# A change to a kernel

A Trainium2 kernel in raw Bass. Each change is traced through the code before it is run; then its result is given, and at the end why.

## The inputs

From the reference program:

~~~python
kernel_name = 'mk_decoder_preln_d2_seqx_r8_6fa470'
~~~

The reference program's inputs, by name, type and shape:

~~~text
x: float32 [16, 64, 128]
ctx_768: float32 [16, 64, 96]
mask_BxS2_bk0: bool [16, 64]
L0_attn_qkv_kernel: float32 [128, 384]
L0_attn_qkv_bias: float32 [1, 384]
L0_xattn_Wq: float32 [128, 128]
L0_xattn_bq: float32 [128]
L0_xattn_Wk: float32 [96, 128]
L0_xattn_bk: float32 [128]
L0_xattn_Wv: float32 [96, 128]
L0_xattn_bv: float32 [128]
L0_ffn_gate_w: float32 [8, 128]
L0_ffn_w1: float32 [8, 128, 128]
L0_ffn_b1: float32 [8, 128]
L0_ffn_w2: float32 [8, 128, 128]
L0_ffn_b2: float32 [8, 128]
L0_ffn_w3: float32 [8, 128, 128]
L0_ffn_b3: float32 [8, 128]
L0_ffn_sw1: float32 [128, 128]
L0_ffn_sb1: float32 [128]
L0_ffn_sw2: float32 [128, 128]
L0_ffn_sb2: float32 [128]
L0_ffn_sw3: float32 [128, 128]
L0_ffn_sb3: float32 [128]
L1_attn_A: float32 [32, 32]
L1_attn_B: float32 [32, 128]
L1_attn_C: float32 [128, 32]
L1_attn_gamma: float32 [128]
L1_attn_beta: float32 [128]
L1_xattn_W_q: float32 [128, 512]
L1_xattn_W_k: float32 [96, 512]
L1_xattn_W_v: float32 [96, 512]
L1_xattn_W_o: float32 [512, 128]
L1_xattn_b_o: float32 [128]
L1_ffn_Wg: float32 [128, 8]
L1_ffn_W1: float32 [8, 128, 256]
L1_ffn_W2: float32 [8, 256, 128]
~~~

## The kernel

This version passes the check below. Parts that the changes do not touch are left out, as marked.

~~~python
import concourse.bass as bass
from concourse import mybir
from contextlib import ExitStack
def decoder_kernel(nc: bass.Bass, w, out):
    fp32 = mybir.dt.float32
    bf16 = mybir.dt.bfloat16
    int32 = mybir.dt.int32
    uint8 = mybir.dt.uint8
    ALU = mybir.AluOpType
    ACT = mybir.ActivationFunctionType
    AX = mybir.AxisListType
    B, S, D = w["x"].shape
    DC = w["ctx_768"].shape[2]
    P = 128
    NT = B * S // P
    N = B * S
    HALF = N // 2
    EPS = 1e-5
    CH, HD = 16, 8
    GT = S // CH
    NPAIR = S // (2 * GT)
    VW = 2 * HD + 1
    VN = 2 * VW
    ATTN_SCALE = 1.0 / (2.0 * D) ** 0.5
# ... lines 25 to 27 left out
    NHP = H1 // 2
# ... lines 29 to 31 left out
    CAP = N // E1
    NS = 32
    BQ = P // NS
    ROUNDS = 6
    CLAMP = 1.0e6
    BITS, STEP = 30, 2
    NC = 2 ** STEP - 1
    HT = NT // 2
    HB = B // 2
    ctx = ExitStack()
    with ctx:
        def sb(name, shape, dt=fp32):
            return ctx.enter_context(nc.sbuf_tensor(name, shape, dt))
        def sem(name):
            return ctx.enter_context(nc.semaphore(name))
        def per_row(ap, n):
            return ap.unsqueeze(2).broadcast_to([ap.shape[0], ap.shape[1], n])
        def per_col(ap, n):
            return ap.unsqueeze(1).broadcast_to([ap.shape[0], n, ap.shape[1]])
        bank = [ctx.enter_context(nc.psum_tensor(f"bank{i}", [P, 512], fp32)) for i in range(8)]
        X = sb("X", [P, NT, D])
        XN = sb("XN", [P, NT, D])
        XT = sb("XT", [P, N])
# ... lines 55 to 57 left out
        CTX = sb("CTX", [P, NT, DC])
        CTXT = sb("CTXT", [DC, N])
        ident = sb("ident", [P, P])
        perm = sb("perm", [P, P], bf16)
        causal = sb("causal", [P, NPAIR, S], bf16)
# ... lines 63 to 80 left out
        BT = sb("BT", [P, NS])
        CT = sb("CT", [P, BQ, D])
# ... lines 83 to 95 left out
        KH = Wb[:, 0:N].rearrange("p (c n t) -> p n c t", c=CH, t=GT)
        VH = Wb[:, N:2 * N].rearrange("p (c n t) -> p n c t", c=CH, t=GT)
        QA = Wb[:, 2 * N:4 * N].rearrange("p (n g a) -> p n g a", g=2, a=S)
# ... lines 99 to 101 left out
        CTXTM = maskf[0:DC, :]
        QKVT = sb("QKVT", [P, 3, N])
        big = sb("big", [P, 16 * N])
        VD = big[:, 0:2 * N].rearrange("p (n r a) -> p n r a", r=2, a=S)
        KB = big[:, 8 * N:].rearrange("p (a n k) -> p a n k", a=NPAIR, k=S)
# ... lines 107 to 110 left out
        QH = V2[:, :, :].rearrange("p c s -> p (c s)").rearrange("p (c n t) -> p n c t", c=CH, t=GT)
        VB = B * NPAIR * VW
        VP = VB
# ... lines 114 to 117 left out
        OT = sb("OT", [P, N])
# ... lines 119 to 122 left out
        PTs = sb("PTs", [P, 2, 512])
# ... lines 124 to 149 left out
        ST = sb("ST", [P, 2, 2, S])
        GA = QKVT[:, 2, :].rearrange("p (t d) -> p t d", d=D)
        GB = XN[:, :, :]
        nanm = QKVT[:, 1, :].bitcast(int32).rearrange("p (t d) -> p t d", d=D)
        qkv_d = [nc.dram_tensor(f"{name}_scratch", [P, N], fp32).ap() for name in ("q", "k", "v")]
        o_d = nc.dram_tensor("o_scratch", [2, P, HALF], fp32).ap()
        def pair_of(name):
            return [sem(f"{name}_a"), sem(f"{name}_b")]
# ... lines 158 to 176 left out
        c_misc = sem("c_misc")
        v_step = sem("v_step")
# ... lines 179 to 207 left out
        vb_act = sem("vb_act")
# ... lines 209 to 213 left out
        a_trc = sem("a_trc")
        a_pv = sem("a_pv")
        a_norm = sem("a_norm")
# ... lines 217 to 264 left out
        r_psum = sem("r_psum")
        r_sub = sem("r_sub")
        r_exp = sem("r_exp")
        r_hit = sem("r_hit")
        r_cnt = sem("r_cnt")
        r_eq = sem("r_eq")
        r_pre = sem("r_pre")
        m_up = sem("m_up")
        m_gelu = sem("m_gelu")
        m_down = sem("m_down")
        m_ys = sem("m_ys")
        m_done = sem("m_done")
        st_out = sem("st_out")
        block = ctx.enter_context(nc.Block())
        def half(h):
            return slice(h * HALF, (h + 1) * HALF)
        def tiles(h):
            return slice(h * HT, (h + 1) * HT)
        def kv_bank(j):
            return 2 + j % 4 if j < 8 else j % 4
        SEARCH = BITS // STEP
        @block.sync
        def _(sp):
            def tokens(ap):
                return ap.rearrange("b s d -> (b s) d").rearrange("(t p) d -> p t d", p=P)
            for h in range(2):
                sp.dma_start(X[:, tiles(h), :], tokens(w["x"])[:, tiles(h), :]).then_inc(ld_x[h], 16)
            sp.dma_start(Wqkv[:, :], w["L0_attn_qkv_kernel"]).then_inc(ld_qkv, 16)
            sp.dma_start(vecs[0:3, :].rearrange("s (c e) -> s c e", e=HD),
                         w["L0_attn_qkv_bias"].rearrange("o (c s e) -> (o s) c e", s=3, e=HD)).then_inc(ld_vecs, 16)
            for row, name in ((3, "L0_xattn_bq"), (4, "L0_xattn_bk"), (13, "L0_ffn_sb1"), (22, "L0_ffn_sb3")):
                sp.dma_start(vecs[row:row + 1, :], w[name].unsqueeze(0)).then_inc(ld_vecs, 16)
            for row, name in ((5, "L0_ffn_b1"), (14, "L0_ffn_b3"), (23, "L0_ffn_gate_w")):
                sp.dma_start(vecs[row:row + 8, :], w[name]).then_inc(ld_vecs, 16)
            sp.dma_start(CTX[:, :, :], tokens(w["ctx_768"])).then_inc(ld_ctx, 16)
            sp.dma_start(Wk0[:, :], w["L0_xattn_Wk"]).then_inc(ld_x0, 16)
            sp.dma_start(Wv0[:, :], w["L0_xattn_Wv"]).then_inc(ld_x0, 16)
            sp.dma_start(Wq0[:, :], w["L0_xattn_Wq"]).then_inc(ld_x0, 16)
            def by_head(s):
                return qkv_d[s].rearrange("(c e) (h x) -> e h c x", e=HD, x=S).rearrange("e h c x -> (e h) c x")
            for s, copied, stored in ((1, k_copied, st_k), (0, q_copied, st_q), (2, v_copied, st_v)):
                sp.wait_ge(copied, 2)
                sp.dma_start(qkv_d[s], QKVT[:, s, :]).then_inc(stored, 16)
            for s, stored, dst, loaded in ((1, st_k, Wb[:, 0:N], ld_kh),
                                           (0, st_q, V2[:, :, :].rearrange("p c s -> p (c s)"), ld_qh),
                                           (2, st_v, Wb[:, N:2 * N], ld_vh)):
                sp.wait_ge(stored, 16)
                sp.dma_start(dst.rearrange("p (c x) -> p c x", x=S), by_head(s)).then_inc(loaded, 16)
            for h in range(2):
                sp.wait_ge(o_act[h], 1)
# ... lines 315 to 332 left out
        def _(pool):
# ... lines 334 to 336 left out
            nc.gpsimd.affine_select(out=ident[:, :], in_=ident[:, :], compare_op=ALU.not_equal, fill=1.0, base=0,
                                    pattern=[[-1, P]], channel_multiplier=1).then_inc(c_ident, 1)
            nc.gpsimd.memset(Apow[:, 0, 0, :], 0.0).then_inc(c_azero, 1)
            nc.gpsimd.memset(att[:, 0:VP], 0.0).then_inc(c_fill, 1)
            nc.gpsimd.memset(CT[:, :, :], 0.0).then_inc(c_fill, 1)
            nc.gpsimd.memset(causal[:, :, :], 0.0).then_inc(c_fill, 1)
            pool.wait_ge(xn_ready[1], HT)
            pool.dma_start(bv0[:, :], w["L0_xattn_bv"].partition_broadcast(P)).then_inc(ld_bv, 16)
            pool.dma_start(masku[:, :], w["mask_BxS2_bk0"].rearrange("b s -> (b s)").partition_broadcast(P)
                           ).then_inc(ld_mask, 16)
            nc.gpsimd.memset(trib[:, :], 1.0).then_inc(c_fill, 1)
            nc.gpsimd.iota(jconst[:, :, :], pattern=[[1, NC], [0, E1]], base=1, channel_multiplier=0).then_inc(c_misc, 1)
            nc.gpsimd.memset(onesb[:, :], 1.0).then_inc(c_misc, 1)
            pool.wait_ge(c_ident, 1)
            nc.gpsimd.tensor_copy(perm[:, :].rearrange("k (g c t) -> k g c t", g=2, c=CH),
                                  ident[:, :].rearrange("k (g t c) -> k g c t", g=2, c=CH)).then_inc(c_misc, 1)
            for e in range(E0):
                nc.gpsimd.memset(em8[:, :, e], float(e - E0)).then_inc(c_misc, 1)
            nc.gpsimd.memset(comb[:, :, E0], 1.0).then_inc(c_misc, 1)
            pool.wait_ge(c_fill, 4)
            for g2 in range(2):
                pool.wait_ge(c_misc, 4 + E0 + g2)
                part = causal[g2 * S:(g2 + 1) * S, :, :]
                nc.gpsimd.affine_select(out=part, in_=part, compare_op=ALU.is_ge, fill=-1.0e38, base=0,
                                        pattern=[[0, NPAIR], [-1, S]], channel_multiplier=1).then_inc(c_misc, 1)
            pool.wait_ge(c_misc, 4 + E0 + 2)
            nc.gpsimd.affine_select(out=trib[:, :], in_=trib[:, :], compare_op=ALU.is_gt, fill=0.0, base=0,
                                    pattern=[[1, P]], channel_multiplier=-1).then_inc(c_misc, 1)
            for p2 in range(2):
                pool.wait_ge(c_misc, 4 + E0 + 3 + p2)
                nc.gpsimd.memset(Vb[p2 * S:(p2 + 1) * S, :, :, p2, 2 * HD], 1.0).then_inc(c_misc, 1)
            pool.wait_ge(c_misc, 4 + E0 + 2 + 1 + 2)
            pool.wait_ge(c_heads, 1)
            pool.wait_ge(ld_kh, 16)
            nc.gpsimd.tensor_scalar(KB[:, NPAIR - 1, :, :].rearrange("p n (c t) -> p n c t", t=GT), KH,
                                    pairs[:, NPAIR - 1:NPAIR], None, ALU.mult).then_inc(kb_pool, 1)
            pool.wait_ge(kb_pool, 1)
            pool.wait_ge(ld_vh, 16)
            nc.gpsimd.tensor_copy(VD[:, :, 0, :].rearrange("p n (c t) -> p n c t", t=GT), VH).then_inc(vd_pool, 1)
            pool.wait_ge(vd_pool, 1)
            for dst, name, one in ((W1a, "L0_ffn_w1", "L0_ffn_sw1"), (W3a, "L0_ffn_w3", "L0_ffn_sw3"),
                                   (W2a, "L0_ffn_w2", "L0_ffn_sw2")):
                pool.dma_start(dst[:, 0:E0, :], w[name].rearrange("e d f -> d e f")).then_inc(ld_f0, 16)
                pool.dma_start(dst[:, E0, :], w[one]).then_inc(ld_f0, 16)
            pool.dma_start(b2a[0:E0, :], w["L0_ffn_b2"]).then_inc(ld_f0, 16)
            pool.dma_start(b2a[E0:E0 + 1, :], w["L0_ffn_sb2"].unsqueeze(0)).then_inc(ld_f0, 16)
# ... lines 383 to 385 left out
            pool.dma_start(Wo1[:, :, :], w["L1_xattn_W_o"].rearrange("(h p) d -> p h d", p=P)).then_inc(ld_x1, 16)
            for dst, name in ((gamma, "L1_attn_gamma"), (beta, "L1_attn_beta"), (bo, "L1_xattn_b_o")):
                pool.dma_start(dst[:, :], w[name].partition_broadcast(P)).then_inc(ld_rows, 16)
            pool.dma_start(Wg[:, :], w["L1_ffn_Wg"]).then_inc(ld_rows, 16)
            for h in range(2):
# ... lines 391 to 409 left out
        C_MISC = 4 + E0 + 2 + 1 + 2
        @block.tensor
        def _(pe):
            mm = nc.tensor.matmul
            def transpose_xn(n, h, b):
                pe.wait_ge(xn_ready[h], HT * (n + 1))
                if n == 2 and h == 1:
                    pe.wait_ge(g_combc[0], 1)
                if n == 3 and h == 0:
                    pe.wait_ge(g_combc[1], 1)
                for t in range(HT):
                    last = nc.tensor.transpose(bank[b][:, t * P:(t + 1) * P], XN[:, h * HT + t, :], ident[:, :])
                last.then_inc(xt_psum[h], 1)
            pe.wait_ge(c_ident, 1)
            pe.wait_ge(ld_vecs, 128)
            nc.tensor.transpose(bank[4][:, 0:31], vecs[:, :], ident[0:31, 0:31]).then_inc(prep_psum, 1)
            pe.wait_ge(c_wp, 1)
            pe.wait_ge(prep_act, 1)
            for h in range(2):
                transpose_xn(0, h, h)
                pe.wait_ge(xt_ready[h], 1)
                for i, s in enumerate((1, 0, 2)):
                    mm(bank[2 + 3 * h + i][:, :], Wp[:, s, :], XT[:, half(h)], start=True, stop=True
                       ).then_inc(p_psum[h], 1)
            pe.wait_ge(ld_ctx, 16)
            for h in range(2):
                pe.wait_ge(xt_ready[h], 1)
                for t in range(HT):
                    last = nc.tensor.transpose(bank[h][0:DC, t * P:(t + 1) * P], CTX[:, HT * h + t, :], ident[:, :])
                last.then_inc(prep_psum, 1)
            pe.wait_ge(ld_ssm, 144)
            pe.wait_ge(k_copied, 1)
            nc.tensor.transpose(bank[2][:, 0:NS], Bn[:, :], ident[0:NS, 0:NS])
            nc.tensor.transpose(bank[2][:, NS:NS + P], Cn[:, :, :].rearrange("p q n -> p (q n)"), ident[:, :])
            nc.tensor.transpose(bank[2][:, NS + P:NS + 2 * P], Apow[:, 0, 0, :], ident[:, :]).then_inc(prep_psum, 1)
            pe.wait_ge(ld_x0, 48)
            pe.wait_ge(prep_act, 3)
            for h in range(2):
                mm(bank[h][:, :], Wk0[:, :], CTXT[:, half(h)], start=True, stop=True).then_inc(prep_psum, 1)
            pe.wait_ge(q_copied, 2)
            pe.wait_ge(v_copied, 2)
            for h in range(2):
                for t in range(HT):
                    last = mm(bank[6 + h][:, t * P:(t + 1) * P], CTXT[:, (HT * h + t) * P:(HT * h + t + 1) * P],
                              Wv0[:, :], start=True, stop=True)
                last.then_inc(v0_psum, 1)
            def transpose_values(g):
                if g == 0:
                    pe.wait_ge(vd_pool, 1)
                    pe.wait_ge(vd_act, 1)
                if g == 2:
                    pe.wait_ge(v0_ready, 2)
                for i in range(4):
                    last = nc.tensor.transpose(bank[4 + g][:, i * P:(i + 1) * P],
                                               VD[:, 4 * g + i, :, :].rearrange("p r a -> p (r a)"), ident[:, :])
                last.then_inc(v2_psum, 1)
            def scores(n):
                if n == 0:
                    pe.wait_ge(c_misc, C_MISC)
                    pe.wait_ge(prep_act, 5)
                    pe.wait_ge(pow_ready, 1)
                if n >= 3:
                    pe.wait_ge(a_sub, n - 2)
                dst = bank[n % 3]
                mm(dst[:, :], perm[:, :], causal[:, :, :].rearrange("p a (t c) -> p a c t", c=CH), start=True,
                   stop=False)
                if n == 0:
                    pe.wait_ge(kb_dve, 4)
                    pe.wait_ge(kb_act, 3)
                    pe.wait_ge(kb_pool, 1)
                    pe.wait_ge(qa_dve, 2)
                mm(dst[:, :], QA[:, n, :, :].rearrange("p g a -> p (g a)"), KB[:, :, n, :], start=False, stop=True).then_inc(a_scores, 1)
            def transpose_probs(n):
                pe.wait_ge(a_exp, n + 1)
                if n == 1:
                    pe.wait_ge(vb_act, 2)
                if n >= 2:
                    pe.wait_ge(a_trc, n - 1)
                for p4 in range(4):
                    last = nc.tensor.transpose(bank[3 + n % 2][:, p4 * P:(p4 + 1) * P],
                                               Es[:, n % 3, p4 * P:(p4 + 1) * P], ident[:, :])
                last.then_inc(a_tr, 1)
            def weigh_values(n):
                pe.wait_ge(a_trc, n + 1)
                if n == 0:
                    pe.wait_ge(vb_act, 4)
                    pe.wait_ge(vb_dve, 4)
                if n >= 1:
                    pe.wait_ge(a_norm, n)
                for p4 in range(4):
                    first = (4 * n + p4) * 2 * VW
                    last = mm(bank[5][:, p4 * VN:(p4 + 1) * VN],
                              PTs[:, n % 2, p4 * P:(p4 + 1) * P], att[:, first:first + VN], start=True, stop=True)
                last.then_inc(a_pv, 1)
            def outputs_by_feature(h):
                pe.wait_ge(a_norm, HB * (h + 1))
                if h == 0:
                    pe.wait_ge(pow_ready, ROUNDS)
                for pair in range(NPAIR):
                    last = nc.tensor.transpose(bank[(6, 0)[h] + pair // 4][0:S, (pair % 4) * P:(pair % 4 + 1) * P],
                                               Opos[:, h, pair, :, :].rearrange("p e b -> p (e b)"), ident[:, :])
                    if pair % 4 == 3:
                        last.then_inc(o_psum[h], 1)
            def power(r):
                pe.wait_ge(pow_ready, r)
                if r == 1:
                    pe.wait_ge(vb_dve, 4)
                mm(bank[7][:, 0:P], Apow[:, r - 1, 1, :], Apow[:, r - 1, 0, :], start=True, stop=True)
                mm(bank[7][:, P:2 * P], Apow[:, r - 1, 0, :], Apow[:, r - 1, 1, :], start=True, stop=True
                   ).then_inc(pow_psum, 1)
            def outputs_by_token(h):
                pe.wait_ge(ld_o[h], 16)
                if h == 0:
                    pe.wait_ge(o_act[0], 1)
                else:
                    pe.wait_ge(b_added[0], 1)
                for t in range(HT):
                    last = nc.tensor.transpose(bank[6][:, t * P:(t + 1) * P],
                                               OT[:, (h * HT + t) * P:(h * HT + t + 1) * P], ident[:, :])
                last.then_inc(x_psum[h], 1)
            def cross0_q(h):
                pe.wait_ge(xt_ready[h], 2)
                mm(bank[6][:, :], Wq0[:, :], XT[:, half(h)], start=True, stop=True).then_inc(b_q[h], 1)
            def cross0_scores(h):
                pe.wait_ge(b_qc[h], 1)
                pe.wait_ge(prep_act, 5)
                for i in range(HB):
                    u, o, r, b = i // 4, (i // 2) % 2, i % 2, h * HB + i
                    last = mm(bank[6][o * S:(o + 1) * S, (2 * u + r) * S:(2 * u + r + 1) * S],
                              Q0T[:, b * S:(b + 1) * S], K0T[:, b * S:(b + 1) * S], start=True, stop=True)
                last.then_inc(b_scores[h], 1)
            def cross0_transpose(h):
                pe.wait_ge(b_prob[h], 1)
                for u in range(2):
                    last = nc.tensor.transpose(bank[6][:, u * P:(u + 1) * P],
                                               E0s[:, h * HALF + u * P:h * HALF + (u + 1) * P], ident[:, :])
                last.then_inc(b_tr[h], 1)
            def cross0_values(h):
                pe.wait_ge(b_trc[h], 1)
                pe.wait_ge(v0_ready, 2)
                for i in range(HB):
                    u, o, r, t = i // 4, (i // 2) % 2, i % 2, i // 2
                    first = h * HALF + 2 * P + u * P + o * S
                    last = mm(bank[6][r * S:(r + 1) * S, t * P:(t + 1) * P], E0s[r * S:(r + 1) * S, first:first + S],
                              V0[r * S:(r + 1) * S, h * HT + t, :], start=True, stop=True)
                last.then_inc(b_pv[h], 1)
            def gate(h):
                pe.wait_ge(xt_ready[h], 3)
                for t in range(HT):
                    tt = h * HT + t
                    last = mm(bank[7][:, t * E0:(t + 1) * E0], XT[:, tt * P:(tt + 1) * P], cols[:, 23:31],
                              start=True, stop=True)
                last.then_inc(g_psum[h], 1)
            def gate_transpose(h):
                pe.wait_ge(g_comb[h], 1)
                for t in range(HT):
                    last = nc.tensor.transpose(bank[7][0:E0 + 1, t * P:(t + 1) * P], comb[:, h * HT + t, :],
                                               ident[:, :])
                last.then_inc(g_combt[h], 1)
            def up0_first(h, e):
                i = (E0 + 1) * h + e
                if i == 0:
                    pe.wait_ge(ld_f0, 128)
                    pe.wait_ge(o_act[1], 1)
                    pe.wait_ge(o_dve[1], 1)
                    pe.wait_ge(kv_ready, 8)
                if e == 0:
                    pe.wait_ge(xt_ready[h], 3)
                if i >= 2:
                    pe.wait_ge(f_silu, i - 1)
                mm(bank[i % 2][:, :], W1a[:, e, :], XT[:, half(h)], start=True, stop=True).then_inc(f_h1, 1)
            def up0_third(h, e):
                i = (E0 + 1) * h + e
                if i >= 2:
                    pe.wait_ge(f_h, i - 1)
                mm(bank[2 + i % 2][:, :], W3a[:, e, :], XT[:, half(h)], start=True, stop=True).then_inc(f_h3, 1)
            def up0(h, e):
                up0_first(h, e)
                up0_third(h, e)
# ... lines 589 to 618 left out
            def inject(h):
                pe.wait_ge(xt_ready[h], 4)
                for q in range(BQ):
                    first = h * HALF + q * 2 * S
                    last = mm(bank[7][q * NS:(q + 1) * NS, 0:2 * S], BT[:, :], XT[:, first:first + 2 * S],
                              start=True, stop=False, skip_group_check=True)
                last.then_inc(s_psum[h], 1)
            def widen(h, r):
                k = 2 ** r
                pe.wait_ge(s_state[h], r + 1)
                dst = bank[7][:, 0:2 * S].rearrange("p (b s) -> p b s", s=S)[:, :, k:S]
                mm(dst, Apow[:, r, 1, :], ST[:, h, :, 0:S - k], start=False, stop=(r == ROUNDS - 1),
                   skip_group_check=True).then_inc(s_psum[h], 1)
            def read_out(h):
                pe.wait_ge(s_state[h], ROUNDS + 1)
                if h == 1:
                    pe.wait_ge(s_gelu[0], 1)
                mm(bank[6][:, :], ST[:, h, :, :].rearrange("p b s -> p (b s)"),
                   CT[:, :, :].rearrange("p q d -> p (q d)"), start=True, stop=True).then_inc(s_y[h], 1)
            def queries1(h, i):
                if i == 0:
                    pe.wait_ge(xt_ready[h], 5)
                    pe.wait_ge(f_part, 2 * (E0 + 1))
                if i >= 2:
                    pe.wait_ge(c_qc[h], i - 1)
                mm(bank[4 + 2 * h + i % 2][:, :], Wq1[:, i * P:(i + 1) * P], XT[:, half(h)], start=True, stop=True
                   ).then_inc(c_q[h], 1)
# ... lines 646 to 662 left out
            def transpose_probs1(t):
                pe.wait_ge(c_prob, t + 1)
                if t >= 1:
                    pe.wait_ge(c_trc, t)
                for hp in range(NHP):
                    last = nc.tensor.transpose(bank[2][:, hp * P:(hp + 1) * P],
                                               Es[:, t % 3, hp * P:(hp + 1) * P], ident[:, :])
                last.then_inc(c_tr, 1)
# ... lines 671 to 683 left out
            def project_out(t):
                pe.wait_ge(c_otc, 2 * t + 2)
                if t >= 1:
                    pe.wait_ge(c_added, t)
                for hp in range(NHP):
                    last = mm(bank[5][:, 0:D], OTs[:, t % 2, hp, :], Wo1[:, hp, :],
                              start=(hp == 0), stop=(hp == NHP - 1))
                last.then_inc(c_wo, 1)
            def up1(e, f, h):
                i = 4 * e + 2 * h + f
                if e == 0 and f == 0:
                    pe.wait_ge(xt_ready[h], 6)
                if i == 0:
                    pe.wait_ge(c_otc, 2 * NT)
                    pe.wait_ge(ld_f1, 16 * (1 + E1))
                if i >= 4:
                    pe.wait_ge(m_gelu, i - 3)
                mm(bank[i % 4][:, :], W1b[:, e, f * P:(f + 1) * P], XT[:, half(h)], start=True, stop=True
                   ).then_inc(m_up, 1)
            def down1(e, h):
                pe.wait_ge(m_gelu, 4 * e + 2 * h + 2)
                if e == 0:
                    pe.wait_ge(c_added, NT)
                else:
                    pe.wait_ge(m_ys, 2 * (e - 1) + h + 1)
                for t in range(HT):
                    tile = slice((HT * h + t) * P, (HT * h + t + 1) * P)
                    for f in range(F1):
                        last = mm(bank[4 + h][:, t * P:(t + 1) * P], hid[:, e % 2, f, tile], W2b[:, e, f, :],
                                  start=(f == 0), stop=(f == F1 - 1))
                last.then_inc(m_down, 1)
            def route(h):
                pe.wait_ge(xt_ready[h], 6)
                for t in range(HT):
                    tt = HT * h + t
                    last = mm(bank[7][:, tt * E1:(tt + 1) * E1], XT[:, tt * P:(tt + 1) * P], Wg[:, :],
                              start=True, stop=True)
                last.then_inc(r_psum, 1)
            def count(i):
                pe.wait_ge(r_hit, i + 1)
                mm(bank[6][:, 0:NC * E1 * NT], onesb[:, :], hit[:, :, :].rearrange("p a t -> p (a t)"),
                   start=True, stop=True).then_inc(r_cnt, 1)
            def count_next(rounds):
                i = next(rounds, None)
                if i is not None:
                    count(i)
                if i == SEARCH:
                    prefix()
            def prefix():
                pe.wait_ge(r_eq, 1)
                mm(bank[7][:, 0:NT * E1], trib[:, :], eqb[:, :, :].rearrange("p t e -> p (t e)"),
                   start=True, stop=False, skip_group_check=True)
                for t in range(NT - 1):
                    last = mm(bank[7][:, (t + 1) * E1:NT * E1], onesb[:, :], per_col(eqb[:, t, :], NT - 1 - t),
                              start=False, stop=(t == NT - 2), skip_group_check=True)
                last.then_inc(r_pre, 1)
# ... lines 740 to 866 left out
        def _(act):
            AF = nc.scalar.activation
            def copy_xt(n, h, b):
                act.wait_ge(xt_psum[h], n + 1)
                AF(XT[:, half(h)], bank[b][:, :], ACT.Copy).then_inc(xt_ready[h], 1)
            act.wait_ge(c_azero, 1)
            for q in range(BQ):
# ... lines 874 to 878 left out
            AF(Wp[:, :, :].rearrange("d s (c e) -> d c s e", e=HD),
               Wqkv[:, :].rearrange("d (c s e) -> d c s e", s=3, e=HD), ACT.Copy).then_inc(c_wp, 1)
            act.wait_ge(prep_psum, 1)
            AF(cols[:, :], bank[4][:, 0:31], ACT.Copy).then_inc(prep_act, 1)
            copy_xt(0, 0, 0)
            act.wait_ge(prep_act, 1)
            def by_head(bank_i):
                return bank[bank_i][:, :].rearrange("p (n h t) -> p n h t", h=CH, t=GT)
            def head_rows(s, h):
                return QKVT[:, s, :].rearrange("p (h n t) -> p n h t", h=CH, t=GT)[:, h * HB:(h + 1) * HB, :, :]
            act.wait_ge(p_psum[0], 1)
            AF(head_rows(1, 0), by_head(2), ACT.Identity, bias=cols[:, 1:2]).then_inc(k_copied, 1)
# ... lines 891 to 897 left out
            for h in range(2):
                act.wait_ge(prep_psum, 2 + h)
                AF(CTXT[:, half(h)], bank[h][0:DC, :], ACT.Copy).then_inc(prep_act, 1)
            act.wait_ge(prep_psum, 4)
            act.wait_ge(c_fill, 4)
            AF(BT[:, :], bank[2][:, 0:NS], ACT.Copy)
            for q in range(BQ):
                rows = slice(q * NS, (q + 1) * NS)
                AF(CT[rows, q, :], bank[2][rows, NS:NS + P], ACT.Copy)
            AF(Apow[:, 0, 1, :], bank[2][:, NS + P:NS + 2 * P], ACT.Copy).then_inc(pow_ready, 1)
            for h in range(2):
                act.wait_ge(prep_psum, 5 + h)
# ... lines 910 to 912 left out
            for a in range(4, 7):
                AF(KB[:, a, :, :].rearrange("p n (c t) -> p n c t", t=GT), KH, ACT.Copy, scale=pairs[:, a:a + 1]
                   ).then_inc(kb_act, 1)
            act.wait_ge(ld_vh, 16)
            AF(VD[:, :, 1, :].rearrange("p n (c t) -> p n c t", t=GT), VH, ACT.Copy).then_inc(vd_act, 1)
            def value_blocks(g):
                act.wait_ge(v2_psum, g + 1)
                act.wait_ge(c_misc, C_MISC)
                for r in range(2):
                    rows = slice(r * S, (r + 1) * S)
                    for g2 in range(2):
                        last = AF(Vb[rows, 4 * g:4 * g + 4, :, r, g2 * HD:(g2 + 1) * HD],
                                  bank[4 + g][rows, :].rearrange("p (n e q r g) -> p n q r g e", n=4, e=HD, r=2, g=2
                                                                 )[:, :, :, r, g2, :], ACT.Copy)
                    last.then_inc(vb_act, 1)
            def power(r):
                act.wait_ge(pow_psum, r)
                AF(Apow[:, r, :, :], bank[7][:, 0:2 * P].rearrange("p (a n) -> p a n", a=2), ACT.Copy
                   ).then_inc(pow_ready, 1)
            def exponentials(n):
                act.wait_ge(a_sub, n + 1)
                AF(Es[:, n % 3, :], Es[:, n % 3, :], ACT.Exp, scale=ATTN_SCALE).then_inc(a_exp, 1)
            def copy_probs(n):
                act.wait_ge(a_tr, n + 1)
                if n >= 2:
                    act.wait_ge(a_pv, n - 1)
                AF(PTs[:, n % 2, :], bank[3 + n % 2][:, :], ACT.Copy).then_inc(a_trc, 1)
            def outputs_by_feature(h):
                act.wait_ge(o_psum[h], 1)
                if h == 1:
                    act.wait_ge(st_o[0], 16)
                AF(OT2[:, :, 0:S // 2].rearrange("p c (q g t) -> p q g c t", q=4, g=2)[:, :, 0, :, :],
                   bank[(6, 0)[h]][0:S, :].rearrange("p (q g c t) -> p q g c t", q=4, g=2, c=CH)[:, :, 0, :, :], ACT.Copy)
                AF(OT2[:, :, 0:S // 2].rearrange("p c (q g t) -> p q g c t", q=4, g=2)[:, :, 1, :, :],
                   bank[(6, 0)[h]][0:S, :].rearrange("p (q g c t) -> p q g c t", q=4, g=2, c=CH)[:, :, 1, :, :], ACT.Copy
                   ).then_inc(o_act[h], 1)
            def cross0_q(h):
                act.wait_ge(b_q[h], 1)
                AF(Q0T[:, half(h)], bank[6][:, :], ACT.Identity, bias=cols[:, 3:4]).then_inc(b_qc[h], 1)
            def cross0_exp(h):
                act.wait_ge(b_sub[h], 1)
                e = E0s[:, h * HALF:h * HALF + 2 * P]
                AF(e, e, ACT.Exp, scale=XATTN0_SCALE).then_inc(b_exp[h], 1)
            def cross0_copy(h):
                act.wait_ge(b_tr[h], 1)
                AF(E0s[:, h * HALF + 2 * P:(h + 1) * HALF], bank[6][:, 0:2 * P], ACT.Copy).then_inc(b_trc[h], 1)
            def gate_exp(h):
                act.wait_ge(g_sub[h], 1)
                AF(rt[:, 1, tiles(h), :], rt[:, 1, tiles(h), :], ACT.Exp).then_inc(g_exp[h], 1)
            def gate_copy(h):
                act.wait_ge(g_combt[h], 1)
                AF(combT[:, half(h)], bank[7][0:E0 + 1, :], ACT.Copy).then_inc(g_combc[h], 1)
            def silu(h, e):
                i = (E0 + 1) * h + e
                act.wait_ge(f_h1, i + 1)
                if i >= 1:
                    act.wait_ge(f_h, i)
                AF(sil0[:, :], bank[i % 2][:, :], ACT.Silu, bias=cols[:, 5 + e:6 + e]).then_inc(f_silu, 1)
            def weigh0(h, e):
                i = (E0 + 1) * h + e
                act.wait_ge(f_out, i + 1)
                act.wait_ge(g_comb[h], 1)
                if i >= 2:
                    act.wait_ge(f_acc, i - 1)
                for t in range(HT):
                    tt = HT * h + t
                    last = AF(part0[:, i % 2, t, :], bank[4 + i % 2][:, t * P:(t + 1) * P], ACT.Copy,
                              scale=comb[:, tt, e:e + 1])
                last.then_inc(f_part, 1)
            def keys_values1(j):
                h, i = j // 8, (j % 8) // 2
                act.wait_ge(kv_psum, j + 1)
                dst = K1T[:, i, half(h)] if j % 2 == 0 else V1[:, HT * h + i, :]
                AF(dst, bank[kv_bank(j)][:, :], ACT.Copy).then_inc(kv_ready, 1)
            def gelu_states(h):
                act.wait_ge(s_y[h], 1)
                AF(GA[:, tiles(h), :], bank[6][:, :].rearrange("p (t d) -> p t d", d=D), ACT.Gelu
                   ).then_inc(s_gelu[h], 1)
            def queries1(h, i):
                act.wait_ge(c_q[h], i + 1)
                AF(Q1T[:, i, half(h)], bank[4 + 2 * h + i % 2][:, :], ACT.Copy).then_inc(c_qc[h], 1)
            def exponentials1(t):
                act.wait_ge(c_sub, t + 1)
                AF(Es[:, t % 3, :], Es[:, t % 3, :], ACT.Exp, scale=XATTN1_SCALE).then_inc(c_exp, 1)
            def copy_probs1(t):
                act.wait_ge(c_tr, t + 1)
                if t >= 2:
                    act.wait_ge(c_pv, t - 1)
                AF(PTs[:, t % 2, :], bank[2][:, :], ACT.Copy).then_inc(c_trc, 1)
            def copy_values1(t):
                act.wait_ge(c_pv, t + 1)
                if t >= 2:
                    act.wait_ge(c_wo, t - 1)
                for b2 in range(2):
                    AF(OTs[:, t % 2, :, b2 * S:(b2 + 1) * S],
                       bank[3 + b2][:, 0:NHP * S].rearrange("p (h n) -> p h n", n=S), ACT.Copy).then_inc(c_otc, 1)
            def gelu(e, f, h):
                i = 4 * e + 2 * h + f
                act.wait_ge(m_up, i + 1)
                if e >= 2:
                    act.wait_ge(m_down, 2 * (e - 2) + h + 1)
                AF(hid[:, e % 2, f, half(h)], bank[i % 4][:, :], ACT.Gelu).then_inc(m_gelu, 1)
            def copy_ys(e, h):
                act.wait_ge(m_down, 2 * e + h + 1)
                AF(ys[:, e, tiles(h), :], bank[4 + h][:, :].rearrange("p (t d) -> p t d", d=D), ACT.Copy
                   ).then_inc(m_ys, 1)
# ... lines 1019 to 1110 left out
        def _(dve):
            V = nc.vector
            steps = [0]
            def then(ins):
                steps[0] += 1
                ins.then_inc(v_step, 1)
                dve.wait_ge(v_step, steps[0])
            def moments(src, h):
                for t in range(h * HT, (h + 1) * HT):
                    last = V.bn_stats(stats[:, t, :], src[:, t, :])
                then(last)
                for t in range(h * HT, (h + 1) * HT):
                    last = V.bn_aggr(mv[:, t, :], stats[:, t, :])
                then(last)
            def root_guess(h):
                r, var, bits = rs[:, 0, tiles(h)], rs[:, 1, tiles(h)], rs[:, 4, tiles(h)]
                then(V.tensor_scalar(var, mv[:, tiles(h), 1], EPS, None, ALU.add))
                then(V.tensor_scalar(bits.bitcast(int32), var.bitcast(int32), 1, None, ALU.logical_shift_right))
                then(V.tensor_tensor(r.bitcast(int32), magic[:, :], bits.bitcast(int32), ALU.subtract))
            def root_third(h):
                r, var, y2, p = (rs[:, i, tiles(h)] for i in range(4))
                then(V.tensor_tensor(y2, r, r, ALU.mult))
                then(V.tensor_tensor(y2, y2, var, ALU.mult))
                then(V.tensor_scalar(p, y2, 0.375, -1.25, ALU.mult, ALU.add))
                then(V.tensor_tensor(p, p, y2, ALU.mult))
                then(V.scalar_tensor_tensor(r, p, 1.875, r, ALU.add, ALU.mult))
            def root_second(h):
                r, var, y2, p = (rs[:, i, tiles(h)] for i in range(4))
                then(V.tensor_tensor(y2, r, r, ALU.mult))
                then(V.scalar_tensor_tensor(p, y2, -0.5, var, ALU.mult, ALU.mult))
                then(V.scalar_tensor_tensor(r, p, 1.5, r, ALU.add, ALU.mult))
            def root(h):
                root_guess(h)
                root_third(h)
                root_second(h)
            def ln_moments(n, h):
                if n == 3:
                    dve.wait_ge(f_acc, (E0 + 1) * (h + 1))
                moments(X, h)
            def ln_apply(n, h):
                if n >= 1:
                    dve.wait_ge(xt_ready[h], n)
                for t in range(h * HT, (h + 1) * HT):
                    V.tensor_scalar(XN[:, t, :], X[:, t, :], mv[:, t, 0:1], rs[:, 0, t:t + 1], ALU.subtract, ALU.mult
                                    ).then_inc(xn_ready[h], 1)
            def layernorm(n, h):
                ln_moments(n, h)
                root(h)
                ln_apply(n, h)
            def less_max(logits, cut, sub_done):
                then(V.tensor_reduce(rv[:, 0, cut], logits, AX.X, ALU.max))
                V.tensor_tensor(rt[:, 1, cut, :], logits, per_row(rv[:, 0, cut], E0), ALU.subtract).then_inc(sub_done, 1)
            def over_sum(cut, exp_done):
                dve.wait_ge(exp_done, 1)
                then(V.tensor_reduce(rv[:, 1, cut], rt[:, 1, cut, :], AX.X, ALU.add))
                then(V.reciprocal(rv[:, 2, cut], rv[:, 1, cut]))
                then(V.tensor_tensor(rt[:, 0, cut, :], rt[:, 1, cut, :], per_row(rv[:, 2, cut], E0), ALU.mult))
            def first_max(src, one_hot, cut):
                then(V.tensor_reduce(rv[:, 3, cut], src, AX.X, ALU.max))
                then(V.tensor_tensor(rt[:, 2, cut, :], src, per_row(rv[:, 3, cut], E0), ALU.is_equal))
                then(V.tensor_tensor(rt[:, 2, cut, :], rt[:, 2, cut, :], em8[:, cut, :], ALU.mult))
                then(V.tensor_reduce(rv[:, 4, cut], rt[:, 2, cut, :], AX.X, ALU.min))
                then(V.tensor_tensor(one_hot, em8[:, cut, :], per_row(rv[:, 4, cut], E0), ALU.is_equal))
# ... lines 1174 to 1181 left out
            for h in range(2):
                dve.wait_ge(prep_act, 1)
                dve.wait_ge(p_psum[h], 2)
                V.tensor_scalar(QKVT[:, 0, :].rearrange("p (h n t) -> p n h t", h=CH, t=GT)[:, h * HB:(h + 1) * HB, :, :],
                                bank[3 + 3 * h][:, :].rearrange("p (n h t) -> p n h t", h=CH, t=GT),
                                cols[:, 0:1], None, ALU.add).then_inc(q_copied, 1)
            def mask_context():
                dve.wait_ge(ld_mask, 16)
                V.tensor_copy(maskf[:, :], masku[:, :]).then_inc(mask_ready, 1)
                dve.wait_ge(mask_ready, 1)
                V.tensor_scalar(maskrow[:, :], maskf[0:1, :], 1.0, 2.0 ** 127, ALU.subtract, ALU.mult
                                ).then_inc(mask_ready, 1)
                dve.wait_ge(mask_ready, 2)
                dve.wait_ge(prep_act, 3)
                V.tensor_tensor(CTXTM, CTXT[:, :], CTXTM, ALU.mult).then_inc(mask_ready, 1)
# ... lines 1197 to 1204 left out
            for a in range(4):
                V.tensor_scalar(KB[:, a, :, :].rearrange("p n (c t) -> p n c t", t=GT), KH, pairs[:, a:a + 1], None,
                                ALU.mult).then_inc(kb_dve, 1)
            dve.wait_ge(ld_qh, 16)
            for g2 in range(2):
                V.tensor_scalar(QA[:, :, g2, :].rearrange("p n (c t) -> p n c t", t=GT), QH, evens[:, g2:g2 + 1], None,
                                ALU.mult).then_inc(qa_dve, 1)
            def value_blocks(g):
                dve.wait_ge(v2_psum, g + 1)
                dve.wait_ge(c_misc, C_MISC)
                for r in range(2):
                    rows = slice(r * S, (r + 1) * S)
                    for g2 in range(2):
                        last = V.tensor_copy(Vb[rows, 4 * g:4 * g + 4, :, r, g2 * HD:(g2 + 1) * HD],
                                             bank[4 + g][rows, :].rearrange("p (n e q r g) -> p n q r g e", n=4, e=HD, r=2,
                                                                            g=2)[:, :, :, r, g2, :])
                    last.then_inc(vb_dve, 1)
            def normalise(n):
                dve.wait_ge(a_pv, n + 1)
                o = bank[5][:, 0:4 * VN].rearrange("p (q v) -> p q v", q=4)[:, :, 0:2 * VW]
                o = o.rearrange("p q (r v) -> p q r v", r=2)
                then(V.reciprocal(rO[:, n, :].rearrange("p (q r) -> p q r", r=2), o[:, :, :, 2 * HD]))
                inv = rO[:, n, :].rearrange("p (q r) -> p q r", r=2)
                for g2 in range(2):
                    rows = slice(g2 * S, (g2 + 1) * S)
                    last = V.tensor_tensor(
                        Opos[rows, n // HB, :, :, n % HB].rearrange("p (q r) e -> p q r e", r=2),
                        o[rows, :, :, g2 * HD:(g2 + 1) * HD],
                        inv[rows, :, :].unsqueeze(3).broadcast_to([S, 4, 2, HD]), ALU.mult)
                last.then_inc(a_norm, 1)
            def subtract_max(n):
                dve.wait_ge(a_scores, n + 1)
                s = bank[n % 3][:, :].rearrange("p (a s) -> p a s", s=S)
                then(V.tensor_reduce(mx0[:, n, :], s, AX.X, ALU.max))
                if n >= 3:
                    dve.wait_ge(a_tr, n - 2)
                V.tensor_tensor(Es[:, n % 3, :].rearrange("p (a s) -> p a s", s=S), s, per_row(mx0[:, n, :], S),
                                ALU.subtract).then_inc(a_sub, 1)
            def outputs_by_feature(h):
                dve.wait_ge(o_psum[h], 2)
                if h == 1:
                    dve.wait_ge(st_o[0], 16)
                for g2 in range(2):
                    last = V.tensor_copy(
                        OT2[:, :, S // 2:S].rearrange("p c (q g t) -> p q g c t", q=4, g=2)[:, :, g2, :, :],
                        bank[(7, 1)[h]][0:S, :].rearrange("p (q g c t) -> p q g c t", q=4, g=2, c=CH)[:, :, g2, :, :])
                last.then_inc(o_dve[h], 1)
            def add_attention(h):
                dve.wait_ge(x_psum[h], 1)
                then(V.tensor_tensor(X[:, tiles(h), :], bank[6][:, :].rearrange("p (t d) -> p t d", d=D),
                                     X[:, tiles(h), :], ALU.add))
            def cross0_sub(h):
                dve.wait_ge(b_scores[h], 1)
                s = bank[6][:, 0:2 * P].rearrange("p (a s) -> p a s", s=S)
                e = E0s[:, h * HALF:h * HALF + 2 * P].rearrange("p (a s) -> p a s", s=S)
                then(V.tensor_reduce(sm[:, NT + h, 0, 0:4], s, AX.X, ALU.max))
                V.tensor_tensor(e, s, per_row(sm[:, NT + h, 0, 0:4], S), ALU.subtract).then_inc(b_sub[h], 1)
            def cross0_prob(h):
                dve.wait_ge(b_exp[h], 1)
                e = E0s[:, h * HALF:h * HALF + 2 * P].rearrange("p (a s) -> p a s", s=S)
                then(V.tensor_reduce(sm[:, NT + h, 1, 0:4], e, AX.X, ALU.add))
                then(V.reciprocal(sm[:, NT + h, 2, 0:4], sm[:, NT + h, 1, 0:4]))
                V.tensor_tensor(e, e, per_row(sm[:, NT + h, 2, 0:4], S), ALU.mult).then_inc(b_prob[h], 1)
            def cross0_add(h):
                dve.wait_ge(b_pv[h], 1)
                V.tensor_tensor(X[:, tiles(h), :], bank[6][:, :].rearrange("p (t d) -> p t d", d=D),
                                X[:, tiles(h), :], ALU.add).then_inc(b_added[h], 1)
                dve.wait_ge(b_added[h], 1)
            def gate_sub(h):
                dve.wait_ge(g_psum[h], 1)
                less_max(bank[7][:, 0:HT * E0].rearrange("p (t e) -> p t e", e=E0), tiles(h), g_sub[h])
            def gate_first(h):
                cut = tiles(h)
                over_sum(cut, g_exp[h])
                first_max(rt[:, 0, cut, :], rt[:, 3, cut, :], cut)
            def gate_second(h):
                cut = tiles(h)
                then(V.scalar_tensor_tensor(rt[:, 4, cut, :], rt[:, 3, cut, :], -2.0, rt[:, 0, cut, :], ALU.mult, ALU.add))
                first_max(rt[:, 4, cut, :], rt[:, 5, cut, :], cut)
                then(V.tensor_tensor(rt[:, 3, cut, :], rt[:, 3, cut, :], rt[:, 5, cut, :], ALU.add))
                V.tensor_tensor(comb[:, cut, 0:E0], rt[:, 3, cut, :], rt[:, 0, cut, :], ALU.mult).then_inc(g_comb[h], 1)
                dve.wait_ge(g_comb[h], 1)
            def gate0(h, e):
                i = (E0 + 1) * h + e
                dve.wait_ge(f_silu, i + 1)
                dve.wait_ge(f_h3, i + 1)
                if i >= 2:
                    dve.wait_ge(f_out, i - 1)
                V.scalar_tensor_tensor(hid0[:, i % 2, :], bank[2 + i % 2][:, :], cols[:, 14 + e:15 + e],
                                       sil0[:, :], ALU.add, ALU.mult).then_inc(f_h, 1)
            def state(h, r):
                dve.wait_ge(s_psum[h], r + 1)
                V.tensor_copy(ST[:, h, :, :], bank[7][:, 0:2 * S].rearrange("p (b s) -> p b s", s=S)
                              ).then_inc(s_state[h], 1)
            def states_moments(h):
                dve.wait_ge(s_gelu[h], 1)
                moments(GA, h)
            def states_apply(h):
                for t in range(h * HT, (h + 1) * HT):
                    last = V.tensor_scalar(GB[:, t, :], GA[:, t, :], mv[:, t, 0:1], rs[:, 0, t:t + 1], ALU.subtract,
                                           ALU.mult)
                then(last)
            def norm_states(h):
                states_moments(h)
                root(h)
                states_apply(h)
            def affine_states(h):
                cut = tiles(h)
                dve.wait_ge(ld_rows, 64)
                then(V.tensor_tensor(GB[:, cut, :], GB[:, cut, :], per_col(gamma[:, :], HT), ALU.mult))
                then(V.tensor_tensor(GB[:, cut, :], GB[:, cut, :], per_col(beta[:, :], HT), ALU.add))
# ... lines 1316 to 1330 left out
            def subtract_max1(t):
                dve.wait_ge(c_scores, t + 1)
                s = bank[t % 2][:, :].rearrange("p (a s) -> p a s", s=S)
                then(V.tensor_reduce(sm[:, t, 0, :], s, AX.X, ALU.max))
                if t >= 3:
                    dve.wait_ge(c_tr, t - 2)
                V.tensor_tensor(Es[:, t % 3, :].rearrange("p (a s) -> p a s", s=S), s,
                                per_row(sm[:, t, 0, :], S), ALU.subtract).then_inc(c_sub, 1)
            def probs1(t):
                dve.wait_ge(c_exp, t + 1)
                e = Es[:, t % 3, :].rearrange("p (a s) -> p a s", s=S)
                then(V.tensor_reduce(sm[:, t, 1, :], e, AX.X, ALU.add))
                V.reciprocal(sm[:, t, 2, :], sm[:, t, 1, :]).then_inc(c_sum, 1)
            def add1(t):
                dve.wait_ge(bo_added, t // HT + 1)
                dve.wait_ge(c_wo, t + 1)
                V.tensor_tensor(X[:, t, :], bank[5][:, 0:D], X[:, t, :], ALU.add).then_inc(c_added, 1)
                if t % HT == HT - 1:
                    dve.wait_ge(c_added, t + 1)
            def search_bits():
                dve.wait_ge(c_misc, C_MISC)
                for i in range(SEARCH):
                    last = V.tensor_scalar(jshift[:, i, :], jconst[:, :, :].rearrange("p j e -> p (j e)"),
                                           BITS - STEP * (i + 1), None, ALU.logical_shift_left)
                then(last)
# ... lines 1356 to 1404 left out
            def add_expert(e):
                for t in range(NT):
                    if t % HT == 0:
                        dve.wait_ge(m_ys, 2 * e + t // HT + 1)
                    last = V.scalar_tensor_tensor(X[:, t, :], ys[:, e, t, :], rt[:, 9, t, e:e + 1], X[:, t, :],
                                                  ALU.mult, ALU.add)
                    if e == E1 - 1:
                        last.then_inc(m_done, 1)
                if e < E1 - 1:
                    then(last)
# ... lines 1415 to 1550 left out
_NAMES = ["x", "ctx_768", "mask_BxS2_bk0", "L0_attn_qkv_kernel", "L0_attn_qkv_bias", "L0_xattn_Wq", "L0_xattn_bq",
# ... lines 1552 to 1556 left out
def kernel(**inputs):
# ... lines 1558 to 1563 left out
    for name in _NAMES:
        a = np.ascontiguousarray(inputs[name])
        arrays[f"in_{name}"] = a
        w[name] = nc.dram_tensor(f"in_{name}", a.shape, _mybir.dt.from_np(a.dtype), kind="ExternalInput").ap()
    out = nc.dram_tensor("out", arrays["in_x"].shape, _mybir.dt.float32, kind="ExternalOutput").ap()
# ... lines 1569 to 1572 left out
~~~

## The check

Each version is built for the chip and then run in the instruction-level simulator with its race detector on. The run must end, and the outputs must be finite and agree with the reference within bounds. A version can fail by a data race, a semaphore race, a deadlock, NaN or inf, wrong values, a read of memory that it has not written, or a refusal by the build. The simulator fills memory that was never written with NaN and refuses most reads of bytes that still belong to an earlier tile.

## Change 1, to the kernel above

~~~diff
--- before.py
+++ after.py
@@ -356,9 +356,9 @@
             pool.wait_ge(c_fill, 4)
             for g2 in range(2):
                 pool.wait_ge(c_misc, 4 + E0 + g2)
-                part = causal[g2 * S:(g2 + 1) * S, :, :]
+                part = causal[g2 * S:(g2 + 1) * S, :, :].rearrange("p a (c t) -> p a c t", t=GT)
                 nc.gpsimd.affine_select(out=part, in_=part, compare_op=ALU.is_ge, fill=-1.0e38, base=0,
-                                        pattern=[[0, NPAIR], [-1, S]], channel_multiplier=1).then_inc(c_misc, 1)
+                                        pattern=[[0, NPAIR], [-1, CH], [-CH, GT]], channel_multiplier=1).then_inc(c_misc, 1)
             pool.wait_ge(c_misc, 4 + E0 + 2)
             nc.gpsimd.affine_select(out=trib[:, :], in_=trib[:, :], compare_op=ALU.is_gt, fill=0.0, base=0,
                                     pattern=[[1, P]], channel_multiplier=-1).then_inc(c_misc, 1)
@@ -471,8 +471,7 @@
                 if n >= 3:
                     pe.wait_ge(a_sub, n - 2)
                 dst = bank[n % 3]
-                mm(dst[:, :], perm[:, :], causal[:, :, :].rearrange("p a (t c) -> p a c t", c=CH), start=True,
-                   stop=False)
+                mm(dst[:, :], perm[:, :], causal[:, :, :].rearrange("p a k -> p (a k)"), start=True, stop=False)
                 if n == 0:
                     pe.wait_ge(kb_dve, 4)
                     pe.wait_ge(kb_act, 3)
@@ -481,12 +480,10 @@
                 mm(dst[:, :], QA[:, n, :, :].rearrange("p g a -> p (g a)"), KB[:, :, n, :], start=False, stop=True).then_inc(a_scores, 1)
             def transpose_probs(n):
                 pe.wait_ge(a_exp, n + 1)
-                if n == 1:
-                    pe.wait_ge(vb_act, 2)
-                if n >= 2:
-                    pe.wait_ge(a_trc, n - 1)
+                if n >= 1:
+                    pe.wait_ge(a_trc, n)
                 for p4 in range(4):
-                    last = nc.tensor.transpose(bank[3 + n % 2][:, p4 * P:(p4 + 1) * P],
+                    last = nc.tensor.transpose(bank[3][:, p4 * P:(p4 + 1) * P],
                                                Es[:, n % 3, p4 * P:(p4 + 1) * P], ident[:, :])
                 last.then_inc(a_tr, 1)
             def weigh_values(n):
@@ -494,11 +491,11 @@
                 if n == 0:
                     pe.wait_ge(vb_act, 4)
                     pe.wait_ge(vb_dve, 4)
-                if n >= 1:
-                    pe.wait_ge(a_norm, n)
+                if n >= 2:
+                    pe.wait_ge(a_norm, n - 1)
                 for p4 in range(4):
                     first = (4 * n + p4) * 2 * VW
-                    last = mm(bank[5][:, p4 * VN:(p4 + 1) * VN],
+                    last = mm(bank[4 + n % 2][:, p4 * VN:(p4 + 1) * VN],
                               PTs[:, n % 2, p4 * P:(p4 + 1) * P], att[:, first:first + VN], start=True, stop=True)
                 last.then_inc(a_pv, 1)
             def outputs_by_feature(h):
@@ -936,7 +933,7 @@
                 act.wait_ge(a_tr, n + 1)
                 if n >= 2:
                     act.wait_ge(a_pv, n - 1)
-                AF(PTs[:, n % 2, :], bank[3 + n % 2][:, :], ACT.Copy).then_inc(a_trc, 1)
+                AF(PTs[:, n % 2, :], bank[3][:, :], ACT.Copy).then_inc(a_trc, 1)
             def outputs_by_feature(h):
                 act.wait_ge(o_psum[h], 1)
                 if h == 1:
@@ -1221,7 +1218,7 @@
                     last.then_inc(vb_dve, 1)
             def normalise(n):
                 dve.wait_ge(a_pv, n + 1)
-                o = bank[5][:, 0:4 * VN].rearrange("p (q v) -> p q v", q=4)[:, :, 0:2 * VW]
+                o = bank[4 + n % 2][:, 0:4 * VN].rearrange("p (q v) -> p q v", q=4)[:, :, 0:2 * VW]
                 o = o.rearrange("p q (r v) -> p q r v", r=2)
                 then(V.reciprocal(rO[:, n, :].rearrange("p (q r) -> p q r", r=2), o[:, :, :, 2 * HD]))
                 inv = rO[:, n, :].rearrange("p (q r) -> p q r", r=2)
~~~

### Trace

1. The hunks in order.
   - Pool: `causal` (SBUF, bf16) is filled through a view with four dimensions and a three-entry pattern. Semaphore `c_misc` is unchanged.
   - `scores`: the mask operand becomes `causal` flattened, instead of the (t c) to (c t) view. Banks 0 to 2.
   - `transpose_probs`: bank `3 + n % 2` becomes bank 3. The `vb_act` wait goes, and `a_trc` ≥ n-1 from n=2 becomes ≥ n from n=1.
   - `weigh_values`: bank 5 becomes `4 + n % 2`. `a_norm` ≥ n from n=1 becomes ≥ n-1 from n=2.
   - `copy_probs`: reads bank 3.
   - `normalise`: reads bank `4 + n % 2`.

2. Sizes. The bank width and the `HALF` copies give HALF=512 and N=1024. Two halves of `causal` cover 128 partitions, so S=64 and B=16. Then GT=4, NPAIR=8, NT=8, HB=8, VW=17, VN=34. The new view of `part` is [64, 8, 16, 4], and the pattern counts are 8, 16, 4. They match dimension for dimension.

3. Does the mask hold the same numbers in the new order? Before, element k of a row was kept where p - k ≥ 0, and the matmul read column (c,t) from k = t*16 + c. Now element (c,t) is stored at c*4 + t and is kept where p - c - 16t ≥ 0, the same test.
   - Try p=20, c=5, t=1: the old form reads k=21 and gives -1.0e38. The new form has 20-5-16=-1 and gives the fill.
   - Try c=4, t=1: both give 0 and are kept.
   - Last element, c=15, t=3: 15+48=63, kept only at p=63 in both.

   Flat column a*64 + c*4 + t is the column order of `KB[:, :, n, :]`, whose k is written as `"p n (c t) -> p n c t"`. Rows still pass through `perm`, which takes output row (g,c,t) from mask row (g,t,c). The test counts rows before that permutation, as before. Values match.

4. Is the operand for Pool or TensorE newly illegal? The view is an ordinary contiguous split with partitions only in dimension 0, starting at 0 and 64. The Trainium skill, on the SBUF page, takes partitions from dimension 0 and leaves later dimensions as element steps in a 4-D layout; three free steps fit that layout. GpSimd touches only SBUF here. The moving operand has 512 columns, one bank. The skill does not list pattern limits for the select itself, so a small build risk stays. Ordering is kept: `pool.wait_ge(c_fill, 4)` before the select, `pe.wait_ge(c_misc, C_MISC)` before the first score.

5. Bank 3 is now single. Can `transpose_probs(n)` overwrite it while ACT still reads? n=0: `a_exp` ≥ 1 only, the same bank as before; the earlier projection in bank 3 was drained behind `pe.wait_ge(q_copied, 2)`. n=1: `a_trc` ≥ 1, so `copy_probs(0)` is complete. n=7: ≥ 7, so copy 6 is complete. n=15: ≥ 15, so copy 14. In the other direction, `copy_probs(n)` waits `a_tr` ≥ n+1, attached to the last transpose. Each reader and writer pair is ordered.

6. Was the removed `vb_act` ≥ 2 needed? It guarded bank 4, which `transpose_values(0)` fills and `value_blocks` reads. The next writer of bank 4 is now `weigh_values(0)`, with `vb_act` ≥ 4 and `vb_dve` ≥ 4. Each `value_blocks` call adds 2, so all four groups (banks 4 to 7) are read out by then. Bank 5 at n=1 comes later on PE and inherits that. Probabilities no longer touch bank 4, so the removed wait protects nothing left behind.

7. Does `weigh_values` reuse a bank too early? n=0 writes bank 4, n=1 writes bank 5, both fresh. n=2 writes bank 4 and waits `a_norm` ≥ 1: `normalise(0)` has finished its last multiply. n=7 writes bank 5 with ≥ 6: `normalise(5)` is the last reader of bank 5. n=15 writes bank 5 with ≥ 14: `normalise(13)`. The `a_norm` increment is on the second of the two multiplies. VectorE is strict FIFO by the Trainium skill's TensorE page, and the reciprocal before them is waited through `then`. Nothing reads the bank later within that call.
   `normalise(n)` reading bank 4 while PE writes bank 5 is a pair in different banks, so no collision.

8. Does the looser `a_norm` wait expose SBUF? `PTs[n % 2]` is rewritten by `copy_probs(n)` after `a_pv` ≥ n-1, the matmul of n-2. `Es[n % 3]` is guarded by `a_tr` ≥ n-2. `rO[:, n, :]` and the `Opos` slot are indexed by n. None depended on `a_norm`.

9. Could the tighter `a_trc` ≥ n make a cycle? `transpose_probs(n)` needs `copy_probs(n-1)`, which needs transpose n-1 (earlier on PE) and `a_pv` ≥ n-2, that is `weigh_values(n-3)`. For n=3 that is `weigh_values(0)`, which needs `a_trc` ≥ 1. A cycle forms only if PE issues a transpose three ahead of the weighing, or if ACT places before `copy_probs(n-1)` something that needs PE work after `transpose_probs(n)`, such as an exponential whose scores come later or a `value_blocks`. The driving loops are in the left-out lines 740 to 866 and 1019 to 1110; nothing printed forms such an order. This remains a residual risk.

10. The next users of banks 3, 4 and 5. `kv_bank` for j=0..7 gives 2,3,4,5,2,3,4,5, and the PE part of `keys_values1` is left out. Bank 3's last reader is `copy_probs(15)`, which PE has waited for through `a_trc` ≥ 16 in `weigh_values(15)`. Bank 4's last reader is now `normalise(14)` on VectorE, and `weigh_values(15)` proves only `normalise(13)`. `outputs_by_feature(1)` waits `a_norm` ≥ HB*2 = 16 on PE, so anything issued after it is safe on both banks. Bank 5 already had `normalise(15)` as its last reader before the change, so key work into banks 4 and 5 already needed such an ordering for bank 5. A guard by `a_trc` alone placed before that wait would fail for bank 4, but no printed line shows one.

11. Do the new reads see written data? `normalise` reads columns 0 to 135 of bank `4 + n % 2`, and `weigh_values` writes four blocks of 34, the same 136. Parity agrees on both sides. Each matmul is a closed group with `start=True, stop=True`, so clearing accumulation bits over the bank harms no open sum.

12. Weighing. The mask relabel is exact, and the bank swap carries matching waits in both directions. The riskiest new access is the write of bank 4 by `weigh_values(n)` against `normalise(n-2)`, closed by `pe.wait_ge(a_norm, n - 1)`. After the loop, `pe.wait_ge(a_norm, HB * (h + 1))` closes it for later work. Remaining doubts are the unseen issue order (steps 9 and 10) and the three-entry select pattern. The forecast is a pass.

Verdict before the run: it passes the check (chance of passing: 84 in 100).

### Result

The version passed the check. It also gave the right result on a Trainium2 chip.

## Why change 1 passed

A near version failed with a data race:

~~~text
PsumBankConflict: PSUM bank conflict (core 0): DVE READ(bank5) and the earlier PE WRITE(bank5) both use PSUM bank 5, partitions 0-31, and nothing orders them: the earlier instruction is PE instruction #82 and engine DVE is only synchronized with PE instructions through #72.
Prior Instruction I-384 :  PE Matmult out=[dt.float32@bank5_set+238:[[512, 128], [1, 34]]] in=[dt.float32@att_set+238:[[4224, 128], [1, 34]], dt.float32@PTs_set+896:[[1024, 128], [1, 128]]] start_tensor_calc=True stop_tensor_calc=True tile_size=(128, 128) tile_position=(0, 0)  update:S[a_pv]++1
[cut]
~~~

From that version to this one (the hunks that bear on the fault; 2 others are left out):

~~~diff
--- before.py
+++ after.py
@@ -281,6 +281,4 @@
         def tiles(h):
             return slice(h * HT, (h + 1) * HT)
-        def pv(n):
-            return bank[5][:, n % 3 * 4 * VN:(n % 3 + 1) * 4 * VN]
         def kv_bank(j):
             return 2 + j % 4 if j < 8 else j % 4
@@ -496,9 +492,9 @@
                     pe.wait_ge(vb_act, 4)
                     pe.wait_ge(vb_dve, 4)
-                if n >= 3:
-                    pe.wait_ge(a_norm, n - 2)
+                if n >= 2:
+                    pe.wait_ge(a_norm, n - 1)
                 for p4 in range(4):
                     first = (4 * n + p4) * 2 * VW
-                    last = mm(pv(n)[:, p4 * VN:(p4 + 1) * VN],
+                    last = mm(bank[4 + n % 2][:, p4 * VN:(p4 + 1) * VN],
                               PTs[:, n % 2, p4 * P:(p4 + 1) * P], att[:, first:first + VN], start=True, stop=True)
                 last.then_inc(a_pv, 1)
@@ -1223,5 +1219,5 @@
             def normalise(n):
                 dve.wait_ge(a_pv, n + 1)
-                o = pv(n).rearrange("p (q v) -> p q v", q=4)[:, :, 0:2 * VW]
+                o = bank[4 + n % 2][:, 0:4 * VN].rearrange("p (q v) -> p q v", q=4)[:, :, 0:2 * VW]
                 o = o.rearrange("p q (r v) -> p q r v", r=2)
                 then(V.reciprocal(rO[:, n, :].rearrange("p (q r) -> p q r", r=2), o[:, :, :, 2 * HD]))
~~~

The exposed place is one PSUM bank shared by PE, which writes weighted values, and DVE, which reads them. In the near version `pv(n)` put three column ranges in `bank[5]` and `weigh_values` waited only `if n >= 3`. The message's PE write starts at column 238 = 136 + 102, and reads `att` at 238 = 7 · 34 and `PTs` at 896 = 512 + 384. So it is `weigh_values(1)`, block 3. The DVE read is likely `normalise(0)`, since nothing made PE wait for it. Disjoint columns did not help: the message names bank 5 and partitions 0-31.

This version writes `bank[4 + n % 2]`. `weigh_values(1)` goes to bank 5 while `normalise(0)` reads bank 4. `weigh_values(n)` reuses a bank only after `pe.wait_ge(a_norm, n - 1)`, when `normalise(n-2)` is done. Bank 4 is free for this because the transposes now use `bank[3]` alone, under `pe.wait_ge(a_trc, n)`.

The deciding rule comes from the message. The PSUM skill page says the same: guard by bank and quadrant, not by address. The original kernel kept one bank safe with `if n >= 1: pe.wait_ge(a_norm, n)`. The mask relabelling keeps the same test, p - c - 16t.

The trace in hindsight. The forecast was right. Step 7 decided it: reuse of a bank two trips later waits for `normalise(n-2)`, and the neighbouring trip is in the other bank. Steps 5 and 6 cleared banks 3 and 4 for that. Steps 9 and 10 rested on left-out driving loops and on the left-out PE part of `keys_values1`. The pass settles, for this build and run, that no cycle forms and no unordered reuse of bank 4 was met, and that the three-entry select pattern from step 4 builds and gives right values, on the chip too.

To carry over. When a PSUM result is double-buffered to loosen a wait between PE and a reading engine, check that the trips allowed to overlap lie in different banks; disjoint columns of one bank still need the wait.
